# On-chip transposition of the last chunk's gram instead of the DRAM round trip, with a reordered plan and earlier splitting of the dense features

A Trainium2 kernel in raw Bass, reviewed for correctness before it was run.

## The reference

~~~python
import numpy as np
import jax
import jax.numpy as jnp
def _softmax(x, axis=-1):
    return jax.nn.softmax(x, axis=axis)
def _gelu(x):
    return jax.nn.gelu(x, approximate=True)
def _silu(x):
    return jax.nn.silu(x)
def _sigmoid(x):
    return jax.nn.sigmoid(x)
def _layernorm(x, axis=-1, eps=1e-05):
    m = jnp.mean(x, axis=axis, keepdims=True)
    v = jnp.var(x, axis=axis, keepdims=True)
    return (x - m) / jnp.sqrt(v + eps)
def _scatter_add(tgt, idx, src, axis=0):
    return tgt.at[idx].add(src)
def _segment_sum(src, seg, n):
    return jax.ops.segment_sum(src, seg, n)
kernel_name = 'mk_dlrm_tower_d1_rec_r8_4ed4d6'
def setup_inputs(seed: int=0):
    np.random.seed(seed)
    _w = jnp.asarray
    def _rec_inputs():
        import jax
        import jax.numpy as jnp
        _tk = jax.random.key(seed)
        ids = jnp.stack([jax.random.randint(jax.random.fold_in(_tk, 200 + f), (2048,), 0, v, jnp.int32) for f, v in enumerate([12500, 1000, 1250, 1000, 1000, 1000, 1000, 12500, 12500, 125000, 1000, 1250, 1000, 12500, 1000, 1250, 1000, 1000, 12500, 12500, 1000, 12500, 12500, 1000, 1250, 1000])], axis=1)
        tbl_0 = 0.05 * jax.random.normal(jax.random.fold_in(_tk, 500 + 0), (12500, 128), jnp.float32)
        tbl_1 = 0.05 * jax.random.normal(jax.random.fold_in(_tk, 500 + 1), (1000, 128), jnp.float32)
        tbl_2 = 0.05 * jax.random.normal(jax.random.fold_in(_tk, 500 + 2), (1250, 128), jnp.float32)
        tbl_3 = 0.05 * jax.random.normal(jax.random.fold_in(_tk, 500 + 3), (1000, 128), jnp.float32)
        tbl_4 = 0.05 * jax.random.normal(jax.random.fold_in(_tk, 500 + 4), (1000, 128), jnp.float32)
        tbl_5 = 0.05 * jax.random.normal(jax.random.fold_in(_tk, 500 + 5), (1000, 128), jnp.float32)
        tbl_6 = 0.05 * jax.random.normal(jax.random.fold_in(_tk, 500 + 6), (1000, 128), jnp.float32)
        tbl_7 = 0.05 * jax.random.normal(jax.random.fold_in(_tk, 500 + 7), (12500, 128), jnp.float32)
        tbl_8 = 0.05 * jax.random.normal(jax.random.fold_in(_tk, 500 + 8), (12500, 128), jnp.float32)
        tbl_9 = 0.05 * jax.random.normal(jax.random.fold_in(_tk, 500 + 9), (125000, 128), jnp.float32)
        tbl_10 = 0.05 * jax.random.normal(jax.random.fold_in(_tk, 500 + 10), (1000, 128), jnp.float32)
        tbl_11 = 0.05 * jax.random.normal(jax.random.fold_in(_tk, 500 + 11), (1250, 128), jnp.float32)
        tbl_12 = 0.05 * jax.random.normal(jax.random.fold_in(_tk, 500 + 12), (1000, 128), jnp.float32)
        tbl_13 = 0.05 * jax.random.normal(jax.random.fold_in(_tk, 500 + 13), (12500, 128), jnp.float32)
        tbl_14 = 0.05 * jax.random.normal(jax.random.fold_in(_tk, 500 + 14), (1000, 128), jnp.float32)
        tbl_15 = 0.05 * jax.random.normal(jax.random.fold_in(_tk, 500 + 15), (1250, 128), jnp.float32)
        tbl_16 = 0.05 * jax.random.normal(jax.random.fold_in(_tk, 500 + 16), (1000, 128), jnp.float32)
        tbl_17 = 0.05 * jax.random.normal(jax.random.fold_in(_tk, 500 + 17), (1000, 128), jnp.float32)
        tbl_18 = 0.05 * jax.random.normal(jax.random.fold_in(_tk, 500 + 18), (12500, 128), jnp.float32)
        tbl_19 = 0.05 * jax.random.normal(jax.random.fold_in(_tk, 500 + 19), (12500, 128), jnp.float32)
        tbl_20 = 0.05 * jax.random.normal(jax.random.fold_in(_tk, 500 + 20), (1000, 128), jnp.float32)
        tbl_21 = 0.05 * jax.random.normal(jax.random.fold_in(_tk, 500 + 21), (12500, 128), jnp.float32)
        tbl_22 = 0.05 * jax.random.normal(jax.random.fold_in(_tk, 500 + 22), (12500, 128), jnp.float32)
        tbl_23 = 0.05 * jax.random.normal(jax.random.fold_in(_tk, 500 + 23), (1000, 128), jnp.float32)
        tbl_24 = 0.05 * jax.random.normal(jax.random.fold_in(_tk, 500 + 24), (1250, 128), jnp.float32)
        tbl_25 = 0.05 * jax.random.normal(jax.random.fold_in(_tk, 500 + 25), (1000, 128), jnp.float32)
        _rk = jax.random.fold_in(_tk, 7)
        r_dense_features = -0.000520686 + 1.00062 * jax.random.normal(jax.random.fold_in(_rk, 101), (2048, 128), jnp.float32)
        W_top1 = 0.0405887 * jax.random.normal(jax.random.fold_in(_tk, 801), (607, 512), jnp.float32)
        W_top2 = 0.0441942 * jax.random.normal(jax.random.fold_in(_tk, 802), (512, 256), jnp.float32)
        W_top3 = 0.0625 * jax.random.normal(jax.random.fold_in(_tk, 803), (256, 1), jnp.float32)
        b_top1 = jnp.zeros((512,), jnp.float32)
        b_top2 = jnp.zeros((256,), jnp.float32)
        return (r_dense_features, ids, tbl_0, tbl_1, tbl_2, tbl_3, tbl_4, tbl_5, tbl_6, tbl_7, tbl_8, tbl_9, tbl_10, tbl_11, tbl_12, tbl_13, tbl_14, tbl_15, tbl_16, tbl_17, tbl_18, tbl_19, tbl_20, tbl_21, tbl_22, tbl_23, tbl_24, tbl_25, W_top1, b_top1, W_top2, b_top2, W_top3)
    r_dense_features, ids, tbl_0, tbl_1, tbl_2, tbl_3, tbl_4, tbl_5, tbl_6, tbl_7, tbl_8, tbl_9, tbl_10, tbl_11, tbl_12, tbl_13, tbl_14, tbl_15, tbl_16, tbl_17, tbl_18, tbl_19, tbl_20, tbl_21, tbl_22, tbl_23, tbl_24, tbl_25, W_top1, b_top1, W_top2, b_top2, W_top3 = _rec_inputs()
    def _L0_rec_setup():
        import jax, jax.numpy as jnp
        import numpy as np
        B, F, D = (2048, 26, 128)
        key = jax.random.key(seed)
        k1, k2 = jax.random.split(key)
        dense_features = jax.random.normal(k1, (B, D), dtype=jnp.float32)
        sparse_values = jax.random.normal(k2, (B, F, D), dtype=jnp.float32)
        return {'dense_features': dense_features, 'sparse_values': sparse_values}
    _L0_rec_all = _L0_rec_setup()
    _L0_rec_in = {k: v for k, v in _L0_rec_all.items() if k in ()}
    del _L0_rec_all
    return {'r_dense_features': r_dense_features, 'ids': ids, 'tbl_0': tbl_0, 'tbl_1': tbl_1, 'tbl_2': tbl_2, 'tbl_3': tbl_3, 'tbl_4': tbl_4, 'tbl_5': tbl_5, 'tbl_6': tbl_6, 'tbl_7': tbl_7, 'tbl_8': tbl_8, 'tbl_9': tbl_9, 'tbl_10': tbl_10, 'tbl_11': tbl_11, 'tbl_12': tbl_12, 'tbl_13': tbl_13, 'tbl_14': tbl_14, 'tbl_15': tbl_15, 'tbl_16': tbl_16, 'tbl_17': tbl_17, 'tbl_18': tbl_18, 'tbl_19': tbl_19, 'tbl_20': tbl_20, 'tbl_21': tbl_21, 'tbl_22': tbl_22, 'tbl_23': tbl_23, 'tbl_24': tbl_24, 'tbl_25': tbl_25, 'W_top1': W_top1, 'b_top1': b_top1, 'W_top2': W_top2, 'b_top2': b_top2, 'W_top3': W_top3}
def reference(r_dense_features, ids, tbl_0, tbl_1, tbl_2, tbl_3, tbl_4, tbl_5, tbl_6, tbl_7, tbl_8, tbl_9, tbl_10, tbl_11, tbl_12, tbl_13, tbl_14, tbl_15, tbl_16, tbl_17, tbl_18, tbl_19, tbl_20, tbl_21, tbl_22, tbl_23, tbl_24, tbl_25, W_top1, b_top1, W_top2, b_top2, W_top3):
    import jax
    import jax.numpy as jnp
    def _L0_rec_ref(dense_features, sparse_values):
        import jax, jax.numpy as jnp
        import numpy as np
        B, F, D = (2048, 26, 128)
        sd = jnp.einsum('bfd,bd->bf', sparse_values, dense_features)
        ss = jnp.einsum('bfd,bgd->bfg', sparse_values, sparse_values)
        iu, ju = jnp.triu_indices(F, k=1)
        pairs = ss[:, iu, ju]
        return jnp.concatenate([dense_features, sd, pairs], axis=1)
    e = jnp.stack([tbl_0[ids[:, 0]], tbl_1[ids[:, 1]], tbl_2[ids[:, 2]], tbl_3[ids[:, 3]], tbl_4[ids[:, 4]], tbl_5[ids[:, 5]], tbl_6[ids[:, 6]], tbl_7[ids[:, 7]], tbl_8[ids[:, 8]], tbl_9[ids[:, 9]], tbl_10[ids[:, 10]], tbl_11[ids[:, 11]], tbl_12[ids[:, 12]], tbl_13[ids[:, 13]], tbl_14[ids[:, 14]], tbl_15[ids[:, 15]], tbl_16[ids[:, 16]], tbl_17[ids[:, 17]], tbl_18[ids[:, 18]], tbl_19[ids[:, 19]], tbl_20[ids[:, 20]], tbl_21[ids[:, 21]], tbl_22[ids[:, 22]], tbl_23[ids[:, 23]], tbl_24[ids[:, 24]], tbl_25[ids[:, 25]]], axis=1)
    z = _L0_rec_ref(r_dense_features, e)
    z = z.reshape(z.shape[0], -1)
    h = jnp.concatenate([z, r_dense_features], axis=1)
    h = jnp.maximum(h @ W_top1 + b_top1, 0.0)
    h = jnp.maximum(h @ W_top2 + b_top2, 0.0)
    y = h @ W_top3
    return y
_drawn_inputs = setup_inputs
def setup_inputs(seed=0):
    import zlib
    import numpy as np
    out = dict(_drawn_inputs(seed))
    spreads = {'b_top1': (0.0, 0.1), 'b_top2': (0.0, 0.1)}
    factors = {}
    for name, (base, spread) in spreads.items():
        noise = np.random.default_rng([zlib.crc32(name.encode()), seed]).standard_normal(out[name].shape)
        drawn = base * np.exp(spread * noise) if base else spread * noise
        out[name] = jnp.asarray(drawn.astype(out[name].dtype))
    for name, factor in factors.items():
        out[name] = (out[name] * factor).astype(out[name].dtype)
    return out
~~~

## The kernel before

This version passed the check below.

~~~python
from contextlib import ExitStack
from itertools import accumulate
import concourse.bass as bass
from concourse import mybir
B, F, D = 2048, 26, 128
H1, H2 = 512, 256
NPAIR = F * (F - 1) // 2
ONE_HOT = (1, 3, 4, 5, 6, 10, 12, 14, 16)
ROWS = 1000
GATHERED = tuple(f for f in range(F) if f not in ONE_HOT)
NO, NG = len(ONE_HOT), len(GATHERED)
COLUMNS = GATHERED + ONE_HOT
CH = 256
NCH = B // CH
TILES = CH // 128
GROUPS = CH // 4
FW = F + 1
KT = 8
KP = ROWS // KT
SPLIT = KP // 16 * 16
TILE_W = 128 * FW
ET_TILES = 3
PHASE = (
    "O4 Z0 Z1 G4 G5 G6 G7 X0 Z2 W0 T0 O5 K0 T1 D0 D1 O6 K1 D2 D3 T2 D4 D5 O7 K2 T3 D6 D7 D8 O8 T4 M0 G0 "
    "G1 G2 G3 T5 O0 T6 Y0 O1 T7 O2 T8 O3 T9").split()
LAST = (
    "O4 Z0 Z1 G4 G5 G6 G7 X0 Z2 W0 T0 O5 K0 T1 D0 D1 O6 K1 D2 D3 T2 D4 D5 O7 K2 T3 D6 D7 D8 O8 T4 M0 G0 "
    "G1 G2 G3 T5 T6 Y0 T7 T8 T9").split()
TAIL = (
    "Z0 Z1 Z2 G4 G5 G6 G7 W0 X0 D0 D1 D2 D3 D4 D5 D6 D7 D8 K0 K1 K2 M0 Y0").split()
END = (
    "X0 Z0 K0 Z1 K1 Z2 K2 M0 Y0").split()
AHEAD = 4
LAST_WRITES, LAST_READS = ("SSAA", "SASASASAS")
G_STEPS = 8
def later(kind, n):
    if kind == "O" and n < AHEAD:
        return 1
    if kind in "ZXKMY":
        return -2
    return -1 if kind in "WDZXKMYy" or kind == "G" and n >= G_STEPS // 2 else 0
PLAN = [(step[0].upper(), p + later(step[0], int(step[1:])), int(step[1:])) for p in range(-1, NCH + 2)
        for step in (PHASE if p < NCH - 1 else LAST if p < NCH else TAIL if p == NCH else END)
        if 0 <= p + later(step[0], int(step[1:])) < NCH]
SIZES = (4, 4, 3, 3, 3)
FIELD_AT = list(accumulate(SIZES, initial=0))
TR_TABLES = max(SIZES)
TR_HALF = len(SIZES)
TR_SLOTS = TILES * TR_HALF
PAIRS = (NO + 1) // 2
G_BANKS = 4
G_GROUPS = GROUPS // G_BANKS
ID_RING = 2
OH_RING = 14
ROW_RING = 6
STAGES = 6
def ends_pair(n):
    return n % 2 == 1 or n == NO - 1
STARTED = [x for x in PLAN if x[0] == "T" or x[0] == "O" and x[2] % 2 == 0]
SLOT = {x: i for i, x in enumerate(STARTED)}
EMPTIED = {(kind, c, n - n % 2 if kind == "O" else n): i for i, (kind, c, n) in enumerate(
    x for x in PLAN if x[0] == "T" or x[0] == "O" and ends_pair(x[2]))}
BLOCKS = ((6, 4, 0, 0), (14, 4, 0, 80), (10, 4, 1, 0), (0, 2, 1, 64), (22, 2, 1, 116), (24, 2, 1, 124),
          (2, 2, 2, 0), (4, 2, 2, 48), (18, 4, 2, 92))
KZ = 3
ZW = KZ * 128
W_READY = 1 + 2 * (KZ + 2)
BIAS_ROW = ZW - 1
QUARTERS = 4
ET_BANKS = 4
LANDED = [16 * sum(block[2] == part for block in BLOCKS) for part in range(KZ)]
def z_inputs():
    rows = [-1] * ZW
    for i0, n, part, at in BLOCKS:
        for j in range(i0 + 1, FW):
            for i in range(i0, i0 + n):
                r = part * 128 + at + (j - i0 - 1) * n + i - i0
                if j == F:
                    rows[r] = D + COLUMNS[i]
                elif j > i:
                    a, b = sorted((COLUMNS[i], COLUMNS[j]))
                    rows[r] = D + F + a * (F - 1) - a * (a - 1) // 2 + b - a - 1
    return rows
def rows_use(c, n):
    i = c * TR_SLOTS + n
    landed = sum(16 * SIZES[j % TR_HALF] for j in range(i % ROW_RING, i + 1, ROW_RING))
    return i % ROW_RING, landed
def wait(eng, sem, value):
    if value > 0:
        eng.wait_ge(sem, value)
def dlrm_tower(nc, dense_t, ids_gather, ids_one_hot, tables, w1_dense, w1_z, w2, b2, w3, out):
    f32, f32r, i32 = mybir.dt.float32, mybir.dt.float32r, mybir.dt.int32
    ALU, ACT = mybir.AluOpType, mybir.ActivationFunctionType
    ctx = ExitStack()
    with ctx:
        def sb(name, shape, dt=f32):
            return ctx.enter_context(nc.sbuf_tensor(name, shape, dt))
        def banks(name, n):
            return [ctx.enter_context(nc.psum_tensor(f"{name}{i}", [128, 512], f32)) for i in range(n)]
        def sem(name):
            return ctx.enter_context(nc.semaphore(name))
        ident = sb("ident", [128, 128])
        first_row = sb("first_row", [128, 1])
        table_hi = sb("table_hi", [128, NO, KT, D], f32r)
        table_lo = sb("table_lo", [128, NO, KT, D], f32r)
        idx = sb("idx", [128, NCH * TILES * NG], i32)
        rows = sb("rows", [128, ROW_RING, TR_TABLES, D])
        idb = sb("idb", [128, ID_RING, 2, CH], i32)
        one_hot = sb("one_hot", [128, OH_RING, CH], f32r)
        xt = [sb(f"xt{i}", [128, CH]) for i in range(2)]
        et = sb("et", [128, ET_TILES * TILE_W])
        gram = sb("gram", [128, GROUPS * F])
        zt_raw = sb("zt_raw", [128, KZ, CH])
        x_parts = [sb(f"x_{part}", [128, CH], f32r) for part in ("hi", "lo")]
        zt_parts = [sb(f"zt_{part}", [128, KZ, CH], f32r) for part in ("hi", "lo")]
        h1_parts = [sb(f"h1_{part}", [128, H1 // 128, CH], f32r) for part in ("hi", "lo")]
        h2 = sb("h2", [128, H2 // 128, CH])
        y = h2[0:1, 0, :]
        spare = et[:, (ET_TILES - 1) * TILE_W:]
        raw = sb("raw", [128, 2560])
        W = KT * D
        staging = [spare[:, i * W:(i + 1) * W] for i in range(3)] + [raw[:, 0:W], raw[:, W:2 * W], gram[:, 0:W]]
        table = [staging[n % STAGES].rearrange("p (k d) -> p k d", k=KT) for n in range(NO)]
        flat_h2, flat_z = [t[:, :, :].rearrange("p a b -> p (a b)") for t in (h2, zt_raw)]
        w1_raw = [flat_h2, flat_z[:, 0:H1], raw[:, 0:H1], raw[:, H1:2 * H1]]
        w1_again = raw[:, 2 * H1:3 * H1]
        w2_raw = raw[:, 3 * H1:5 * H1]
        w1_parts = [sb(f"w1_{part}", [128, 1 + KZ, H1], f32r) for part in ("hi", "lo")]
        w2_parts = [sb(f"w2_{part}", [128, H1 // 128, H2], f32r) for part in ("hi", "lo")]
        w3s = sb("w3s", [128, H2 // 128])
        b2s = sb("b2s", [128, H2 // 128])
        gram_rows = nc.dram_tensor("gram_rows", (F, F, QUARTERS, GROUPS), f32).ap()
        et_ps = banks("et_ps", ET_BANKS)
        g_ps = banks("g_ps", 2)
        m_ps = banks("m_ps", 2)
        idx_in = [sem(f"idx_in{i}") for i in range(2)]
        idb_in = [sem(f"idb_in{i}") for i in range(ID_RING)]
        table_in = [sem(f"table_in{n}") for n in range(NO)]
        xt_in = [sem(f"xt_in{i}") for i in range(2)]
        w_in = [sem(f"w_in{i}") for i in range(KZ + 3)]
        consts = sem("consts")
        table_hi_done = sem("table_hi_done")
        table_lo_done = sem("table_lo_done")
        w_ready = sem("w_ready")
        one_set = sem("one_set")
        z_in = [sem(f"z_in{n}") for n in range(KZ)]
        written = sem("written")
        g_cleared = sem("g_cleared")
        rows_in = [sem(f"rows_in{j}") for j in range(ROW_RING)]
        oh_ready = sem("oh_ready")
        oh_used = sem("oh_used")
        t_done = sem("t_done")
        et_copied = sem("et_copied")
        xt_copied = sem("xt_copied")
        g_done = sem("g_done")
        g_copied = sem("g_copied")
        zt_hi_done = sem("zt_hi_done")
        zt_split = sem("zt_split")
        x_hi_done = sem("x_hi_done")
        x_split = sem("x_split")
        h1_sums = sem("h1_sums")
        h1_hi_done = sem("h1_hi_done")
        h1_split = sem("h1_split")
        h2_sums = sem("h2_sums")
        h2_done = sem("h2_done")
        y_sums = sem("y_sums")
        y_copied = sem("y_copied")
        y_out = sem("y_out")
        waits_apart = sem("waits_apart")
        block = ctx.enter_context(nc.Block())
        def apart(eng):
            eng.sem_inc(waits_apart, 1)
        def et_tile(tile):
            return et[:, tile % ET_TILES * TILE_W:(tile % ET_TILES + 1) * TILE_W]
        def et_fields(tile, f, n):
            return et_tile(tile).rearrange("d (b f) -> d f b", f=FW)[:, f:f + n, :]
        def write_gram(eng, c, name):
            writes = [q for q in range(QUARTERS) if name == (LAST_WRITES[q] if c == NCH - 1 else "S")]
            if writes:
                eng.wait_ge(g_copied, (c + 1) * G_BANKS)
                for part in range(KZ):
                    wait(eng, z_in[part], c * LANDED[part])
            for q in writes:
                src = gram[32 * q + 1:32 * q + FW, :].rearrange("j (i g) -> j i g", i=F)
                eng.dma_start(gram_rows[:, :, q, :], src).then_inc(written, 16)
        def read_block(eng, c, n, name):
            i0, width, part, at = BLOCKS[n]
            if name == (LAST_READS[n] if c == NCH - 1 else "S"):
                eng.wait_ge(written, (c + 1) * 16 * QUARTERS)
                wait(eng, zt_split, c * KZ)
                if part == KZ - 1:
                    eng.wait_ge(one_set, 1)
                src = gram_rows[i0:F, i0:i0 + width].rearrange("j i q g -> j i (q g)")
                eng.dma_start(zt_raw[at:at + width * (F - i0), part, :], src).then_inc(z_in[part], 16)
        @block.sync
        def _(sp):
            def load_ids(pair):
                c, i = divmod(pair, PAIRS)
                before, half = divmod(pair - ID_RING, PAIRS)
                wait(sp, oh_ready, (before * NO + min(2 * half + 2, NO)) * KT)
                n = min(2, NO - 2 * i)
                src = ids_one_hot[c:c + 1, 2 * i:2 * i + n, :]
                sp.dma_start(idb[:, pair % ID_RING, 0:n, :], src.broadcast_to([128, n, CH]))\
                    .then_inc(idb_in[pair % ID_RING], 16)
            def load_dense(c):
                wait(sp, xt_copied, c - 1)
                wait(sp, x_split, c - 1)
                sp.dma_start(xt[c % 2][:, :], dense_t[:, c * CH:(c + 1) * CH]).then_inc(xt_in[c % 2], 16)
            first = TILES * NG
            sp.dma_start(idx[:, 0:first], ids_gather[:, 0:first]).then_inc(idx_in[0], 16)
            load_ids(0)
            for n, f in enumerate(ONE_HOT):
                if n >= STAGES:
                    sp.wait_ge(table_lo_done, n - STAGES + 1)
                src = tables[f].rearrange("(p k) d -> p k d", k=KT)
                sp.dma_start(table[n][0:SPLIT], src[0:SPLIT]).then_inc(table_in[n], 16)
                sp.dma_start(table[n][SPLIT:KP], src[SPLIT:KP]).then_inc(table_in[n], 16)
                if n == 1:
                    load_ids(1)
                if n == 4:
                    load_dense(0)
                if n in (5, 7, NO - 1):
                    load_ids({5: 2, 7: 3}.get(n, PAIRS - 1))
            loaded = PAIRS
            sp.dma_start(idx[:, first:], ids_gather[:, first:]).then_inc(idx_in[1], 16)
            load_dense(1)
            sp.wait_ge(table_lo_done, 5)
            sp.dma_start(w1_raw[0], w1_dense[0:D, :]).then_inc(w_in[0], 16)
            sp.dma_start(w1_again, w1_dense[D:, :]).then_inc(w_in[0], 16)
            for k in range(KZ):
                sp.dma_start(w1_raw[1 + k], w1_z[k * 128:(k + 1) * 128, :]).then_inc(w_in[1 + k], 16)
            sp.dma_start(w2_raw.rearrange("p (k n) -> p k n", n=H2), w2.rearrange("(k p) n -> p k n", p=128))\
                .then_inc(w_in[KZ + 1], 16)
            sp.dma_start(b2s[:, :], b2).then_inc(w_in[KZ + 2], 16)
            sp.dma_start(w3s[:, :], w3).then_inc(w_in[KZ + 2], 16)
            for kind, c, n in PLAN:
                if kind == "O" and ends_pair(n):
                    pair = c * PAIRS + n // 2 + ID_RING
                    if loaded <= pair < NCH * PAIRS:
                        load_ids(pair)
                        if pair % PAIRS == 0 and pair // PAIRS >= 2:
                            load_dense(pair // PAIRS)
                if kind == "W":
                    write_gram(sp, c, "S")
                if kind == "D":
                    read_block(sp, c, n, "S")
        @block.gpsimd
        def _(pool):
            nc.gpsimd.memset(ident[:, :], 0.0).then_inc(consts, 1)
            nc.gpsimd.iota(first_row[:, :], [[0, 1]], base=0, channel_multiplier=KT,
                           allow_small_or_imprecise_dtypes=True).then_inc(consts, 1)
            pool.wait_ge(consts, 2)
            nc.gpsimd.affine_select(out=ident[:, :], in_=ident[:, :], compare_op=ALU.not_equal, fill=1.0,
                                    base=0, pattern=[[-1, 128]], channel_multiplier=1).then_inc(consts, 1)
            pool.wait_ge(idx_in[0], 16)
            for i in range(NCH * TR_SLOTS):
                if i == TR_SLOTS:
                    pool.wait_ge(idx_in[1], 16)
                wait(pool, t_done, i - ROW_RING + 1)
                apart(pool)
                tile, j = divmod(i, TR_HALF)
                for n in range(SIZES[j]):
                    k = FIELD_AT[j] + n
                    nc.gpsimd.indirect_dma_start(
                        out=rows[:, i % ROW_RING, n, :], out_offset=None, in_=tables[GATHERED[k]],
                        in_offset=bass.IndirectOffsetOnAxis(idx[:, tile * NG + k:tile * NG + k + 1], 0))\
                        .then_inc(rows_in[i % ROW_RING], 16)
        @block.scalar
        def _(act):
            def table_hi_part(n):
                act.wait_ge(table_in[n], 32)
                nc.scalar.copy(table_hi[0:KP, n], table[n][0:KP]).then_inc(table_hi_done, 1)
            for n in range(STAGES):
                table_hi_part(n)
            for kind, c, n in PLAN:
                if kind == "O" and n == 0:
                    wait(act, g_done, (c - 1) * G_BANKS + G_BANKS // 2)
                    if c == 1:
                        act.wait_ge(table_lo_done, NO)
                    act.wait_ge(xt_in[c % 2], (c // 2 + 1) * 16)
                    for t in range(TILES):
                        last = nc.scalar.copy(et_fields(TILES * c + t, F, 1)[:, 0, :].rearrange("d (q g) -> d q g", q=4),
                                              xt[c % 2][:, :].rearrange("d (q t g) -> d t q g", q=4, t=TILES)[:, t])
                    last.then_inc(xt_copied, 1)
                if kind == "O" and ends_pair(n):
                    act.wait_ge(oh_used, (c * NO + n + 1) * KT)
                    held = n % 2 + 1
                    src = et_ps[SLOT["O", c, n - n % 2] % ET_BANKS][:, 0:held * CH]\
                        .rearrange("d (f t b) -> d t f b", f=held, t=TILES)
                    for t in range(TILES):
                        last = nc.scalar.copy(et_fields(TILES * c + t, NG + n - n % 2, held), src[:, t])
                    last.then_inc(et_copied, 1)
                if kind == "O" and c == 0 and n + STAGES < NO:
                    table_hi_part(n + STAGES)
                if kind == "T":
                    act.wait_ge(t_done, c * TR_SLOTS + n + 1)
                    tile, j = divmod(c * TR_SLOTS + n, TR_HALF)
                    src = et_ps[SLOT["T", c, n] % ET_BANKS][:, 0:SIZES[j] * 128]
                    nc.scalar.copy(et_fields(tile, FIELD_AT[j], SIZES[j]),
                                   src.rearrange("d (f b) -> d f b", f=SIZES[j])).then_inc(et_copied, 1)
                if kind == "G" and n % 2 == 1:
                    bank = n // 2
                    act.wait_ge(g_done, c * G_BANKS + bank + 1)
                    if c == 0 and n == 1:
                        act.wait_ge(table_lo_done, NO)
                    if c > 0 and n == 1:
                        act.wait_ge(written, c * 16 * QUARTERS)
                    dst = gram[:, :].rearrange("p (f g) -> p g f", f=F)[:, bank * G_GROUPS:(bank + 1) * G_GROUPS, :]
                    src = g_ps[bank % 2][:, 0:G_GROUPS * F].rearrange("p (g f) -> p g f", f=F)
                    nc.scalar.copy(dst, src).then_inc(g_copied, 1)
                if kind == "W":
                    write_gram(act, c, "A")
                if kind == "D":
                    read_block(act, c, n, "A")
                if kind == "Z":
                    act.wait_ge(z_in[n], (c + 1) * LANDED[n])
                    if c == 0:
                        act.wait_ge(w_ready, W_READY)
                    wait(act, h1_sums, 2 * c)
                    nc.scalar.copy(zt_parts[0][:, n, :], zt_raw[:, n, :]).then_inc(zt_hi_done, 1)
                if kind == "K" and n == KZ - 1:
                    if c == 0:
                        act.wait_ge(w_ready, W_READY)
                        act.wait_ge(w_in[KZ + 2], 32)
                    wait(act, h2_sums, c)
                    for half in range(2):
                        act.wait_ge(h1_sums, 2 * c + half + 1)
                        nc.scalar.activation(h1_parts[0][:, 2 * half:2 * half + 2, :],
                                             m_ps[half][:, :].rearrange("p (m b) -> p m b", m=2), ACT.Relu)\
                            .then_inc(h1_hi_done, 1)
                if kind == "M":
                    act.wait_ge(h2_sums, c + 1)
                    wait(act, y_out, c * 16)
                    for m in range(2):
                        last = nc.scalar.activation(h2[:, m, :], m_ps[0][:, m * CH:(m + 1) * CH], ACT.Relu,
                                                    bias=b2s[:, m:m + 1])
                    last.then_inc(h2_done, 1)
                if kind == "Y":
                    act.wait_ge(y_sums, c + 1)
                    nc.scalar.copy(y, m_ps[1][0:1, 0:CH]).then_inc(y_copied, 1)
                    act.wait_ge(y_copied, c + 1)
                    act.dma_start(out[:, c * CH:(c + 1) * CH], y).then_inc(y_out, 16)
            act.wait_ge(y_out, NCH * 16)
        @block.vector
        def _(dve):
            for bank in g_ps:
                nc.vector.memset(bank[:, 0:G_GROUPS * F], 0.0).then_inc(g_cleared, 1)
            def split_parts(parts, src, hi_done, count, done):
                hi, lo = parts
                nc.vector.tensor_copy(hi, src).then_inc(hi_done, 1)
                dve.wait_ge(hi_done, count)
                nc.vector.tensor_tensor(lo, src, hi.bitcast(f32), ALU.subtract).then_inc(done, 1)
            def table_lo_part(n):
                dve.wait_ge(table_hi_done, n + 1)
                nc.vector.tensor_tensor(table_lo[0:KP, n], table[n][0:KP], table_hi[0:KP, n].bitcast(f32),
                                        ALU.subtract).then_inc(table_lo_done, 1)
            def build(unit):
                c, n = divmod(unit, NO)
                pair = c * PAIRS + n // 2
                if n % 2 == 0:
                    dve.wait_ge(idb_in[pair % ID_RING], (pair // ID_RING + 1) * 16)
                for k in range(KT):
                    at = unit * KT + k
                    wait(dve, oh_used, at - OH_RING + 1)
                    nc.vector.tensor_scalar(one_hot[0:KP, at % OH_RING, :], idb[0:KP, pair % ID_RING, n % 2, :],
                                            first_row[0:KP, 0:1], float(k), ALU.subtract, ALU.is_equal)\
                        .then_inc(oh_ready, 1)
                if unit + 1 < NO:
                    table_lo_part(unit + 1)
            def split_x(c):
                wait(dve, h1_sums, 2 * c)
                dve.wait_ge(xt_in[c % 2], (c // 2 + 1) * 16)
                split_parts([t[:, :] for t in x_parts], xt[c % 2][:, :], x_hi_done, c + 1, x_split)
            def split_weights(k):
                if k == 0:
                    dve.wait_ge(w_in[0], 32)
                    nc.vector.tensor_tensor(w1_raw[0], w1_raw[0], w1_again, ALU.add).then_inc(w_ready, 1)
                    dve.wait_ge(w_ready, 1)
                else:
                    dve.wait_ge(w_in[k], 16)
                if k <= KZ:
                    split_parts([t[:, k, :] for t in w1_parts], w1_raw[k], w_ready, 2 * k + 2, w_ready)
                else:
                    split_parts([t[:, :, :] for t in w2_parts], w2_raw.rearrange("p (k n) -> p k n", n=H2),
                                w_ready, 2 * k + 2, w_ready)
            nc.vector.memset(zt_raw[96:128, KZ - 1, :], 1.0).then_inc(one_set, 1)
            dve.wait_ge(consts, 3)
            table_lo_part(0)
            build(0)
            for kind, c, n in PLAN:
                if kind == "O" and c * NO + n + 1 < NCH * NO:
                    build(c * NO + n + 1)
                    if c == 1 and n < KZ + 2:
                        split_weights(n)
                if kind == "G" and c == 0 and n == G_STEPS - 1:
                    split_x(0)
                if kind == "Z":
                    dve.wait_ge(zt_hi_done, c * KZ + n + 1)
                    nc.vector.tensor_tensor(zt_parts[1][:, n, :], zt_raw[:, n, :], zt_parts[0][:, n, :].bitcast(f32),
                                            ALU.subtract).then_inc(zt_split, 1)
                if kind == "K" and n == KZ - 1:
                    for half in range(2):
                        dve.wait_ge(h1_hi_done, 2 * c + half + 1)
                        hi, lo = [t[:, 2 * half:2 * half + 2, :] for t in h1_parts]
                        nc.vector.scalar_tensor_tensor(lo, m_ps[half][:, :].rearrange("p (m b) -> p m b", m=2), 0.0,
                                                       hi.bitcast(f32), ALU.max, ALU.subtract).then_inc(h1_split, 1)
                    if c + 1 < NCH:
                        split_x(c + 1)
        @block.tensor
        def _(pe):
            pe.wait_ge(consts, 3)
            def first_layer(c, k):
                for m in range(4):
                    for a, b in ((0, 0), (1, 0), (0, 1)):
                        rhs = zt_parts[b][:, k - 1, :] if k else x_parts[b][:, :]
                        last = nc.tensor.matmul(m_ps[m // 2][:, m % 2 * CH:(m % 2 + 1) * CH],
                                                w1_parts[a][:, k, m * 128:(m + 1) * 128], rhs,
                                                start=k == m % 2 == 0 and (a, b) == (0, 0),
                                                stop=k == KZ and m % 2 == 1 and (a, b) == (0, 1))
                    if k == KZ and m % 2 == 1:
                        last.then_inc(h1_sums, 1)
            for kind, c, n in PLAN:
                if (kind == "T" or kind == "O" and n % 2 == 0) and SLOT[kind, c, n] >= ET_BANKS:
                    pe.wait_ge(et_copied, EMPTIED[STARTED[SLOT[kind, c, n] - ET_BANKS]] + 1)
                if kind == "T":
                    place, landed = rows_use(c, n)
                    ps = et_ps[SLOT["T", c, n] % ET_BANKS]
                    pe.wait_ge(rows_in[place], landed)
                    for k in range(SIZES[n % TR_HALF]):
                        last = nc.tensor.transpose(ps[:, k * 128:(k + 1) * 128], rows[:, place, k, :], ident[:, :])
                    last.then_inc(t_done, 1)
                if kind == "O":
                    ps = et_ps[SLOT["O", c, n - n % 2] % ET_BANKS]
                    for k in range(KT):
                        at = (c * NO + n) * KT + k
                        pe.wait_ge(oh_ready, at + 1)
                        for part in (table_hi, table_lo):
                            last = nc.tensor.matmul(ps[:, n % 2 * CH:(n % 2 + 1) * CH], part[0:KP, n, k, :],
                                                    one_hot[0:KP, at % OH_RING, :], start=k == 0 and part is table_hi,
                                                    stop=k == KT - 1 and part is table_lo)
                        last.then_inc(oh_used, 1)
                if kind == "G":
                    bank = n // 2
                    if c == 0 and n == 0:
                        pe.wait_ge(g_cleared, 2)
                    if n % (G_STEPS // 2) == 0:
                        slot = (n // (G_STEPS // 2) + 1) * TR_HALF - 1
                        pe.wait_ge(et_copied, max(EMPTIED["T", c, slot], EMPTIED["O", c, (NO - 1) // 2 * 2]) + 1)
                        pe.wait_ge(xt_copied, c + 1)
                    if n % 2 == 0:
                        wait(pe, g_copied, c * G_BANKS + bank - 1)
                    e = et_tile(TILES * c + n // (G_STEPS // 2))
                    for i in range(GROUPS // G_STEPS):
                        grp = n * GROUPS // G_STEPS + i
                        for q in range(4):
                            at, col = (32 * q + grp % 32) * FW, grp % G_GROUPS * F
                            last = nc.tensor.matmul(g_ps[bank % 2][32 * q:32 * q + FW, col:col + F], e[:, at:at + FW],
                                                    e[:, at:at + F], start=True, stop=True)
                    if n % 2 == 1:
                        last.then_inc(g_done, 1)
                if kind == "X":
                    if c == 0:
                        pe.wait_ge(w_ready, W_READY)
                    pe.wait_ge(x_split, c + 1)
                    wait(pe, h1_split, 2 * c)
                    wait(pe, y_copied, c)
                    first_layer(c, 0)
                if kind == "K":
                    pe.wait_ge(zt_split, c * KZ + n + 1)
                    first_layer(c, n + 1)
                if kind == "M":
                    for m in range(2):
                        for k in range(4):
                            if m == 0 and k == 0:
                                pe.wait_ge(h1_split, 2 * c + 1)
                            if m == 0 and k == 2:
                                pe.wait_ge(h1_split, 2 * c + 2)
                            for a, b in ((0, 0), (1, 0), (0, 1)):
                                last = nc.tensor.matmul(m_ps[0][:, m * CH:(m + 1) * CH],
                                                        w2_parts[a][:, k, m * 128:(m + 1) * 128],
                                                        h1_parts[b][:, k, :],
                                                        start=k == 0 and (a, b) == (0, 0),
                                                        stop=k == 3 and (a, b) == (0, 1))
                    last.then_inc(h2_sums, 1)
                if kind == "Y":
                    pe.wait_ge(h2_done, c + 1)
                    for k in range(H2 // 128):
                        last = nc.tensor.matmul(m_ps[1][0:1, 0:CH], w3s[:, k:k + 1], h2[:, k, :],
                                                start=k == 0, stop=k == H2 // 128 - 1)
                    last.then_inc(y_sums, 1)
def kernel(**inputs):
    import numpy as np
    import concourse.bacc as bacc
    from concourse.bass_utils import run_bass_kernel_spmd
    nc = bacc.Bacc("TRN2", target_bir_lowering=False, num_devices=1)
    arrays = {}
    def give(name, a):
        a = np.ascontiguousarray(a)
        arrays[name] = a
        return nc.dram_tensor(name, a.shape, mybir.dt.from_np(a.dtype), kind="ExternalInput").ap()
    ids = np.asarray(inputs["ids"])
    gather = ids[:, list(GATHERED)].reshape(NCH, QUARTERS, TILES, 32, NG).transpose(1, 3, 0, 2, 4)\
        .reshape(128, NCH * TILES * NG)
    one_hot = ids[:, list(ONE_HOT)].reshape(NCH, QUARTERS, TILES, 32, NO).transpose(0, 4, 2, 1, 3).reshape(NCH, NO, CH)
    w1 = np.asarray(inputs["W_top1"])
    z_rows = np.array(z_inputs())
    w1_z = np.zeros((ZW, H1), w1.dtype)
    w1_z[z_rows >= 0] = w1[z_rows[z_rows >= 0]]
    w1_z[BIAS_ROW] = np.asarray(inputs["b_top1"])
    args = [
        give("dense_t", np.asarray(inputs["r_dense_features"]).T),
        give("ids_gather", gather),
        give("ids_one_hot", one_hot),
        [give(f"tbl_{f}_in", np.asarray(inputs[f"tbl_{f}"])) for f in range(F)],
        give("w1_dense", np.concatenate([w1[:D], w1[D + F + NPAIR:]])),
        give("w1_z", w1_z),
        give("w2", np.asarray(inputs["W_top2"])),
        give("b2", np.asarray(inputs["b_top2"]).reshape(H2 // 128, 128).T),
        give("w3", np.asarray(inputs["W_top3"]).reshape(H2 // 128, 128).T),
    ]
    out = nc.dram_tensor("out", (1, B), mybir.dt.float32, kind="ExternalOutput").ap()
    dlrm_tower(nc, *args, out)
    r = run_bass_kernel_spmd(nc, [arrays], core_ids=[0])
    return r.results[0]["out"].reshape(B, 1)
~~~

## The change

The last chunk has nothing left to hide its trip through `gram_rows` in DRAM. Its gram is therefore turned on chip: TensorE transposes `gram` into `et_ps` (step A), ScalarE and VectorE copy the pieces in block order into the unused `et` slot `turned`, and TensorE transposes that into `g_ps` (step V), from which the hi and lo parts are made directly.
The phases are reordered so that the gram, first-layer and one-hot work of neighbouring chunks interleave more finely, and the separate END phase disappears.
`split_x` now waits only for the dense part of the first layer through `x_used`, so the next chunk's dense features are ready earlier.

~~~diff
--- before.py
+++ after.py
@@ -20,28 +20,25 @@
 SPLIT = KP // 16 * 16
 TILE_W = 128 * FW
 ET_TILES = 3
 PHASE = (
-    "O4 Z0 Z1 G4 G5 G6 G7 X0 Z2 W0 T0 O5 K0 T1 D0 D1 O6 K1 D2 D3 T2 D4 D5 O7 K2 T3 D6 D7 D8 O8 T4 M0 G0 "
-    "G1 G2 G3 T5 O0 T6 Y0 O1 T7 O2 T8 O3 T9").split()
+    "O4 Z0 Z1 G4 X0 G5 T0 O5 G6 Z2 K0 T1 G7 W0 O6 K1 T2 O7 D0 D1 D2 T3 D3 D4 D5 O8 T4 D6 D7 D8 K2 G0 O0 "
+    "G1 M0 G2 T5 Y0 G3 T6 O1 T7 O2 T8 O3 T9").split()
 LAST = (
-    "O4 Z0 Z1 G4 G5 G6 G7 X0 Z2 W0 T0 O5 K0 T1 D0 D1 O6 K1 D2 D3 T2 D4 D5 O7 K2 T3 D6 D7 D8 O8 T4 M0 G0 "
-    "G1 G2 G3 T5 T6 Y0 T7 T8 T9").split()
+    "O4 Z0 Z1 G4 X0 G5 T0 O5 G6 Z2 K0 T1 G7 W0 O6 K1 T2 O7 D0 D1 D2 T3 D3 D4 D5 O8 T4 D6 D7 D8 K2 G0 T5 "
+    "G1 M0 G2 T6 Y0 G3 z0 z1 x0 k0 T7 z2 k1 k2 T8 m0 y0 T9").split()
 TAIL = (
-    "Z0 Z1 Z2 G4 G5 G6 G7 W0 X0 D0 D1 D2 D3 D4 D5 D6 D7 D8 K0 K1 K2 M0 Y0").split()
-END = (
-    "X0 Z0 K0 Z1 K1 Z2 K2 M0 Y0").split()
+    "G4 G5 x0 G6 G7 A0 A1 A2 A3 V0 A4 A5 z0 V1 A6 V2 z1 k0 z2 k1 k2 m0 y0").split()
 AHEAD = 4
-LAST_WRITES, LAST_READS = ("SSAA", "SASASASAS")
 G_STEPS = 8
 def later(kind, n):
     if kind == "O" and n < AHEAD:
         return 1
     if kind in "ZXKMY":
         return -2
-    return -1 if kind in "WDZXKMYy" or kind == "G" and n >= G_STEPS // 2 else 0
-PLAN = [(step[0].upper(), p + later(step[0], int(step[1:])), int(step[1:])) for p in range(-1, NCH + 2)
-        for step in (PHASE if p < NCH - 1 else LAST if p < NCH else TAIL if p == NCH else END)
+    return -1 if kind in "WDAVZXKMYzxkmy" or kind == "G" and n >= G_STEPS // 2 else 0
+PLAN = [(step[0].upper(), p + later(step[0], int(step[1:])), int(step[1:])) for p in range(-1, NCH + 1)
+        for step in (PHASE if p < NCH - 1 else LAST if p < NCH else TAIL)
         if 0 <= p + later(step[0], int(step[1:])) < NCH]
 SIZES = (4, 4, 3, 3, 3)
 FIELD_AT = list(accumulate(SIZES, initial=0))
 TR_TABLES = max(SIZES)
@@ -65,11 +62,16 @@
 KZ = 3
 ZW = KZ * 128
 W_READY = 1 + 2 * (KZ + 2)
 BIAS_ROW = ZW - 1
+BLOCKS_END = ZW - 4
 QUARTERS = 4
 ET_BANKS = 4
 LANDED = [16 * sum(block[2] == part for block in BLOCKS) for part in range(KZ)]
+LAST_GROUPS = (((6, 7, 8, 9), (0,), "A"), ((14, 15, 16, 17), (1,), "V"), ((10, 11, 12, 13), (2,), "A"),
+               ((0, 1, 22, 23), (3, 4), "V"), ((24, 25, 2, 3), (5, 6), "V"), ((4, 5), (7,), "A"),
+               ((18, 19, 20, 21), (8,), "V"))
+LAST_OF_PART = (1, 4, 6)
 def z_inputs():
     rows = [-1] * ZW
     for i0, n, part, at in BLOCKS:
         for j in range(i0 + 1, FW):
@@ -143,8 +145,13 @@
         table_lo_done = sem("table_lo_done")
         w_ready = sem("w_ready")
         one_set = sem("one_set")
         z_in = [sem(f"z_in{n}") for n in range(KZ)]
+        a_done = sem("a_done")
+        a_copied_act = sem("a_copied_act")
+        a_copied_dve = sem("a_copied_dve")
+        ones_turned = sem("ones_turned")
+        v_done = sem("v_done")
         written = sem("written")
         g_cleared = sem("g_cleared")
         rows_in = [sem(f"rows_in{j}") for j in range(ROW_RING)]
         oh_ready = sem("oh_ready")
@@ -157,8 +164,9 @@
         zt_hi_done = sem("zt_hi_done")
         zt_split = sem("zt_split")
         x_hi_done = sem("x_hi_done")
         x_split = sem("x_split")
+        x_used = sem("x_used")
         h1_sums = sem("h1_sums")
         h1_hi_done = sem("h1_hi_done")
         h1_split = sem("h1_split")
         h2_sums = sem("h2_sums")
@@ -173,26 +181,41 @@
         def et_tile(tile):
             return et[:, tile % ET_TILES * TILE_W:(tile % ET_TILES + 1) * TILE_W]
         def et_fields(tile, f, n):
             return et_tile(tile).rearrange("d (b f) -> d f b", f=FW)[:, f:f + n, :]
-        def write_gram(eng, c, name):
-            writes = [q for q in range(QUARTERS) if name == (LAST_WRITES[q] if c == NCH - 1 else "S")]
-            if writes:
-                eng.wait_ge(g_copied, (c + 1) * G_BANKS)
-                for part in range(KZ):
-                    wait(eng, z_in[part], c * LANDED[part])
-            for q in writes:
+        def write_gram(eng, c):
+            eng.wait_ge(g_copied, (c + 1) * G_BANKS)
+            for part in range(KZ):
+                wait(eng, z_in[part], c * LANDED[part])
+            for q in range(QUARTERS):
                 src = gram[32 * q + 1:32 * q + FW, :].rearrange("j (i g) -> j i g", i=F)
                 eng.dma_start(gram_rows[:, :, q, :], src).then_inc(written, 16)
-        def read_block(eng, c, n, name):
+        def read_block(eng, c, n):
             i0, width, part, at = BLOCKS[n]
-            if name == (LAST_READS[n] if c == NCH - 1 else "S"):
-                eng.wait_ge(written, (c + 1) * 16 * QUARTERS)
-                wait(eng, zt_split, c * KZ)
-                if part == KZ - 1:
-                    eng.wait_ge(one_set, 1)
-                src = gram_rows[i0:F, i0:i0 + width].rearrange("j i q g -> j i (q g)")
-                eng.dma_start(zt_raw[at:at + width * (F - i0), part, :], src).then_inc(z_in[part], 16)
+            eng.wait_ge(written, (c + 1) * 16 * QUARTERS)
+            wait(eng, zt_split, c * KZ)
+            if part == KZ - 1:
+                eng.wait_ge(one_set, 1)
+            src = gram_rows[i0:F, i0:i0 + width].rearrange("j i q g -> j i (q g)")
+            eng.dma_start(zt_raw[at:at + width * (F - i0), part, :], src).then_inc(z_in[part], 16)
+        turned = et_tile(TILES * NCH - 3)[0:GROUPS, 0:QUARTERS * ZW].rearrange("g (q r) -> g q r", q=QUARTERS)
+        def last_z(part):
+            return g_ps[part // 2][:, part % 2 * CH:(part % 2 + 1) * CH]
+        def a_copies(name, n):
+            return sum(who == name for _, _, who in LAST_GROUPS[:n + 1])
+        def await_turned(eng, n):
+            wait(eng, a_copied_act, a_copies("A", n))
+            wait(eng, a_copied_dve, a_copies("V", n))
+        def copy_group(copy, n, done):
+            columns, blocks, _ = LAST_GROUPS[n]
+            for block in blocks:
+                i0, width, part, at = BLOCKS[block]
+                src = et_ps[n % ET_BANKS][0:GROUPS, columns.index(i0) * 128:(columns.index(i0) + width) * 128]\
+                    .rearrange("g (i q j) -> g q j i", i=width, q=QUARTERS)[:, :, i0 + 1:FW, :]
+                rows_at = part * 128 + at
+                last = copy(turned[:, :, rows_at:rows_at + width * (F - i0)]
+                            .rearrange("g q (j i) -> g q j i", i=width), src)
+            last.then_inc(done, 1)
         @block.sync
         def _(sp):
             def load_ids(pair):
                 c, i = divmod(pair, PAIRS)
@@ -237,14 +260,14 @@
                 if kind == "O" and ends_pair(n):
                     pair = c * PAIRS + n // 2 + ID_RING
                     if loaded <= pair < NCH * PAIRS:
                         load_ids(pair)
-                        if pair % PAIRS == 0 and pair // PAIRS >= 2:
-                            load_dense(pair // PAIRS)
+                if kind == "O" and n == 6 and 1 <= c < NCH - 1:
+                    load_dense(c + 1)
                 if kind == "W":
-                    write_gram(sp, c, "S")
+                    write_gram(sp, c)
                 if kind == "D":
-                    read_block(sp, c, n, "S")
+                    read_block(sp, c, n)
         @block.gpsimd
         def _(pool):
             nc.gpsimd.memset(ident[:, :], 0.0).then_inc(consts, 1)
             nc.gpsimd.iota(first_row[:, :], [[0, 1]], base=0, channel_multiplier=KT,
@@ -272,9 +295,9 @@
                 nc.scalar.copy(table_hi[0:KP, n], table[n][0:KP]).then_inc(table_hi_done, 1)
             for n in range(STAGES):
                 table_hi_part(n)
             for kind, c, n in PLAN:
-                if kind == "O" and n == 0:
+                if kind == "O" and n == 1:
                     wait(act, g_done, (c - 1) * G_BANKS + G_BANKS // 2)
                     if c == 1:
                         act.wait_ge(table_lo_done, NO)
                     act.wait_ge(xt_in[c % 2], (c // 2 + 1) * 16)
@@ -307,18 +330,21 @@
                         act.wait_ge(written, c * 16 * QUARTERS)
                     dst = gram[:, :].rearrange("p (f g) -> p g f", f=F)[:, bank * G_GROUPS:(bank + 1) * G_GROUPS, :]
                     src = g_ps[bank % 2][:, 0:G_GROUPS * F].rearrange("p (g f) -> p g f", f=F)
                     nc.scalar.copy(dst, src).then_inc(g_copied, 1)
-                if kind == "W":
-                    write_gram(act, c, "A")
-                if kind == "D":
-                    read_block(act, c, n, "A")
+                if kind == "A" and LAST_GROUPS[n][2] == "A":
+                    act.wait_ge(a_done, n + 1)
+                    copy_group(nc.scalar.copy, n, a_copied_act)
                 if kind == "Z":
-                    act.wait_ge(z_in[n], (c + 1) * LANDED[n])
+                    if c == NCH - 1:
+                        act.wait_ge(v_done, n + 1)
+                    else:
+                        act.wait_ge(z_in[n], (c + 1) * LANDED[n])
                     if c == 0:
                         act.wait_ge(w_ready, W_READY)
                     wait(act, h1_sums, 2 * c)
-                    nc.scalar.copy(zt_parts[0][:, n, :], zt_raw[:, n, :]).then_inc(zt_hi_done, 1)
+                    src = last_z(n) if c == NCH - 1 else zt_raw[:, n, :]
+                    nc.scalar.copy(zt_parts[0][:, n, :], src).then_inc(zt_hi_done, 1)
                 if kind == "K" and n == KZ - 1:
                     if c == 0:
                         act.wait_ge(w_ready, W_READY)
                         act.wait_ge(w_in[KZ + 2], 32)
@@ -367,9 +393,9 @@
                         .then_inc(oh_ready, 1)
                 if unit + 1 < NO:
                     table_lo_part(unit + 1)
             def split_x(c):
-                wait(dve, h1_sums, 2 * c)
+                wait(dve, x_used, c)
                 dve.wait_ge(xt_in[c % 2], (c // 2 + 1) * 16)
                 split_parts([t[:, :] for t in x_parts], xt[c % 2][:, :], x_hi_done, c + 1, x_split)
             def split_weights(k):
                 if k == 0:
@@ -393,20 +419,27 @@
                     if c == 1 and n < KZ + 2:
                         split_weights(n)
                 if kind == "G" and c == 0 and n == G_STEPS - 1:
                     split_x(0)
+                if kind == "K" and n == 0 and c + 1 < NCH:
+                    split_x(c + 1)
                 if kind == "Z":
                     dve.wait_ge(zt_hi_done, c * KZ + n + 1)
-                    nc.vector.tensor_tensor(zt_parts[1][:, n, :], zt_raw[:, n, :], zt_parts[0][:, n, :].bitcast(f32),
+                    src = last_z(n) if c == NCH - 1 else zt_raw[:, n, :]
+                    nc.vector.tensor_tensor(zt_parts[1][:, n, :], src, zt_parts[0][:, n, :].bitcast(f32),
                                             ALU.subtract).then_inc(zt_split, 1)
+                if kind == "A" and n == 0:
+                    dve.wait_ge(a_done, 1)
+                    nc.vector.memset(turned[:, :, BLOCKS_END:ZW], 1.0).then_inc(ones_turned, 1)
+                if kind == "A" and LAST_GROUPS[n][2] == "V":
+                    dve.wait_ge(a_done, n + 1)
+                    copy_group(nc.vector.tensor_copy, n, a_copied_dve)
                 if kind == "K" and n == KZ - 1:
                     for half in range(2):
                         dve.wait_ge(h1_hi_done, 2 * c + half + 1)
                         hi, lo = [t[:, 2 * half:2 * half + 2, :] for t in h1_parts]
                         nc.vector.scalar_tensor_tensor(lo, m_ps[half][:, :].rearrange("p (m b) -> p m b", m=2), 0.0,
                                                        hi.bitcast(f32), ALU.max, ALU.subtract).then_inc(h1_split, 1)
-                    if c + 1 < NCH:
-                        split_x(c + 1)
         @block.tensor
         def _(pe):
             pe.wait_ge(consts, 3)
             def first_layer(c, k):
@@ -418,8 +451,10 @@
                                                 start=k == m % 2 == 0 and (a, b) == (0, 0),
                                                 stop=k == KZ and m % 2 == 1 and (a, b) == (0, 1))
                     if k == KZ and m % 2 == 1:
                         last.then_inc(h1_sums, 1)
+                if k == 0:
+                    last.then_inc(x_used, 1)
             for kind, c, n in PLAN:
                 if (kind == "T" or kind == "O" and n % 2 == 0) and SLOT[kind, c, n] >= ET_BANKS:
                     pe.wait_ge(et_copied, EMPTIED[STARTED[SLOT[kind, c, n] - ET_BANKS]] + 1)
                 if kind == "T":
@@ -457,8 +492,24 @@
                             last = nc.tensor.matmul(g_ps[bank % 2][32 * q:32 * q + FW, col:col + F], e[:, at:at + FW],
                                                     e[:, at:at + F], start=True, stop=True)
                     if n % 2 == 1:
                         last.then_inc(g_done, 1)
+                if kind == "A":
+                    pe.wait_ge(g_copied, NCH * G_BANKS)
+                    if n >= ET_BANKS:
+                        await_turned(pe, n - ET_BANKS)
+                    for k, i in enumerate(LAST_GROUPS[n][0]):
+                        last = nc.tensor.transpose(et_ps[n % ET_BANKS][0:GROUPS, k * 128:(k + 1) * 128],
+                                                   gram[:, i * GROUPS:(i + 1) * GROUPS], ident[:, :])
+                    last.then_inc(a_done, 1)
+                if kind == "V":
+                    await_turned(pe, LAST_OF_PART[n])
+                    if n == KZ - 1:
+                        pe.wait_ge(ones_turned, 1)
+                    for q in range(QUARTERS):
+                        last = nc.tensor.transpose(last_z(n)[:, q * GROUPS:(q + 1) * GROUPS],
+                                                   turned[:, q, n * 128:(n + 1) * 128], ident[0:GROUPS, 0:GROUPS])
+                    last.then_inc(v_done, 1)
                 if kind == "X":
                     if c == 0:
                         pe.wait_ge(w_ready, W_READY)
                     pe.wait_ge(x_split, c + 1)
~~~

## The check

The check is the build for the chip, then a run in the instruction-level simulator with its race detector on. The run must end, and the outputs must be finite and agree with the reference within bounds. The ways it can end:

A. it passes
B. a data race: two accesses to the same memory (SBUF, PSUM or DRAM) that nothing orders, a PSUM bank conflict among them
C. a semaphore race: a wait that different increments can meet, or an increment or clear that is not ordered with a wait and can change what the wait sees
D. deadlock or hang: instructions wait on each other for ever, whether the build finds the cycle, the simulator stops, or the run times out
E. NaN or inf turns up in an output or on the way
F. wrong values: finite, but they differ from the reference by more than the check allows
G. a read of memory that was never written or still holds another tile's data, or an access out of bounds
H. the build refuses the kernel: no space, an operand or instruction that the hardware rules do not allow, or a check of the builder such as low-precision accumulation
I. the chip stops the program with an error

## The review, before the run

**PSUM banks in the tail (least trust).** `last_z(part)` is `g_ps[part // 2][:, part % 2 * CH:...]`. Parts 0 and 1 are therefore the two halves of one bank, `g_ps[0]`, across all 128 partitions.

- PE's tail order is A0 A1 A2 A3 V0 A4 A5 V1 A6 V2. V1 writes columns 256:512 of `g_ps[0]`.
- V1 waits only on `await_turned(pe, LAST_OF_PART[1])`, which is group 4: `a_copied_act >= 2` (groups 0, 2) and `a_copied_dve >= 3` (groups 1, 3, 4).
- ACT runs A0, A2, A5, z0. Its z0 reads `g_ps[0]` columns 0:256 after `v_done >= 1`. The two ACT increments that V1 needs come from A0 and A2, so V1 may run during z0.
- DVE's z0 also reads that bank, and it follows the group 4 copy, so the third DVE increment does not cover it either.
- Neither `zt_hi_done` nor `zt_split` is waited on before V1. Its position after `z0` in `TAIL` orders nothing across engines.
- The next step repeats the pattern: ACT's z1 reads `g_ps[0]` after `v_done >= 2` while DVE's z0 may still be reading it.

The bytes are disjoint, so a byte-level view sees no hazard. The Trainium skill's PSUM page says that two engines on one bank and quadrant collide even at disjoint columns. A rough estimate starts V1 as DVE finishes group 4, about when ACT leaves A5 for z0, so real overlap is likely. Other PSUM reuse in this kernel is handed over by whole bank: `m_ps[half]`, `g_ps[bank % 2]` and the four `et_ps`.

**`et_ps` in step A: safe.** A0 to A3 wait for `g_copied` 32, which ACT reaches after its T9 copy. A4, A5 and A6 wait for groups 0, 1 and 2, the previous users of their banks.

**`turned`: safe.** It is et slot 13 % 3 = 1. The last chunk uses tiles 14 and 15, slots 2 and 0. Tile 13's last readers, G4 to G7 of chunk 6, precede `a_done` on PE. ACT and DVE write disjoint columns.

**Coverage and layout: safe.**
- Part 0 is 80+48 rows, part 1 is 64+52+8+4, and part 2 is 48+44+32 plus four ones from 380. All 384 columns are written.
- V2 waits for `ones_turned`.
- Row `at+(j-i0-1)*width+i-i0` and column `q*64+g` match the DRAM path.
- `LAST_OF_PART` (1, 4, 6) covers the blocks of each part.

**Uninitialised gram rows: safe.** Partitions 27–31 of each quadrant hold the zeros of the initial `g_ps` memset.

**Dense features: safe.** `x_used` rises once per `first_layer(c, 0)`, and `split_x(c)` waits for c. `load_dense(c + 1)` at O6, for c from 1 to 6, loads chunks 2 to 7 and waits until chunk c-1 has been copied and split. That split is at K0 of chunk c-2 (chunk 0's is at its G7), earlier in the same phase. The ACT copy at O1 still precedes the first pair's write to `et`.

**DRAM path for chunks 0 to 6: safe.** ACT's G1 of chunk 7 waits for `written` 448, which is 7 × 64. Dropping chunk 7's writes leaves no wait unmet.

**Deadlock: none found.** Each wait refers to the same or an earlier plan step. In the tail, V2 needs DVE's A6, which follows DVE's z0. That needs ACT's z0, which needs only A5, V0 and `h1_sums` 14. In LAST, K0 of chunk 5 splits x for chunk 6 before `x0`, and `k0` splits chunk 7.

**Semaphores: safe.** ACT and DVE count on separate `a_copied_*`, and each new semaphore has one incrementing engine.

**Build: safe.** Patterns have three free dimensions, the DVE subtraction has one PSUM input, and the transposes are fp32 to fp32 with `ident[0:64, 0:64]` matching 64 partitions.

**Numerics: safe.** The turned values are plain fp32 transposes and copies of the same gram.

Chances: A 22%, B 66%, C 2%, D 3%, E 1%, F 2%, G 1%, H 2%, I 1%.

Forecast: B.

## The result

The version failed with a data race.

~~~text
PsumBankConflict: PSUM bank conflict (core 0): PE WRITE(g_ps0) and the earlier Activation READ(g_ps0) both use PSUM bank 4, partitions 0-31, and nothing orders them: the earlier instruction is Activation instruction #284 and engine PE is only synchronized with Activation instructions through #282. Two engines may not access one 2048-byte PSUM bank within the same 32-partition quadrant at the same time, reads included and whether or not their bytes overlap (here partitions 0-127 on Activation and 0-127 on PE): the bank is one single-ported RAM per partition and the hardware does not arbitrate. On trn2 the NEFF runs to completion and NRT reports TRAINIUM_NC_ERROR_TYPE_PSUM_COLLISION (NRT_EXEC_COMPLETED_WITH_ERR, code 1004), a colliding read can return corrupted data and a colliding Activation or DVE write is mostly dropped; measured for every pairing of a PE write, an Activation read or write and a DVE read or write in one block, clean across quadrants and across banks. Order the two with a semaphore wait, or put them on different banks. (neuron-cc's scheduler fences such pairs, in a pass concourse does not run; Tile serializes the accesses to each PSUM bank.)
Prior Instruction I-1982 : ACT TensorCopy wait:S[h1_sums]>=14 out=[dt.float32r@zt_hi_set:[[768, 128], [1, 256]]] in=[dt.float32@g_ps0_set:[[512, 128], [1, 256]]]  update:S[zt_hi_done]++1
Current Instruction I-8302 :  PE Matmult wait:S[a_copied_dve]>=3 out=[dt.float32@g_ps0_set+256:[[512, 128], [1, 64]]] in=[dt.float32@ident_set:[[128, 64], [1, 64]], dt.float32@et_set+3584:[[10368, 64], [1, 128]]] start_tensor_calc=True stop_tensor_calc=True is_transpose=True tile_size=(64, 128) tile_position=(0, 0) 
~~~

## The repair

A later version passed the same check. Against the failing version:

~~~diff
--- before.py
+++ after.py
@@ -199,7 +199,7 @@
             eng.dma_start(zt_raw[at:at + width * (F - i0), part, :], src).then_inc(z_in[part], 16)
         turned = et_tile(TILES * NCH - 3)[0:GROUPS, 0:QUARTERS * ZW].rearrange("g (q r) -> g q r", q=QUARTERS)
         def last_z(part):
-            return g_ps[part // 2][:, part % 2 * CH:(part % 2 + 1) * CH]
+            return (g_ps + et_ps[ET_BANKS - 1:])[part][:, 0:CH]
         def a_copies(name, n):
             return sum(who == name for _, _, who in LAST_GROUPS[:n + 1])
         def await_turned(eng, n):
~~~

## Why

The fault is the bank layout in `last_z`: `return g_ps[part // 2][:, part % 2 * CH:(part % 2 + 1) * CH]`. Parts 0 and 1 of the last chunk's z share the bank `g_ps[0]`, in columns 0:256 and 256:512, across all 128 partitions. Before the change, the Z step read its source from `zt_raw` in SBUF, where no bank rule applied.

The message names both sides. The PE write goes to `g_ps0_set+256` and waits on `a_copied_dve` >= 3. It reads `et_set+3584`, which is slot 1 (3456) plus 128, so q = 0 and rows 128:256 of `turned`. That is the first transpose of V1. The Activation read has `h1_sums` >= 14 = 2 * 7 and writes the first 256 columns of `zt_hi`. That is z0 of chunk 7.

Nothing orders z0 before V1:

- V1 runs `await_turned(pe, LAST_OF_PART[n])` with group 4, hence `a_copied_act` >= 2 (groups 0 and 2) and `a_copied_dve` >= 3 (groups 1, 3 and 4).
- ACT runs the copies of groups 0, 2 and 5, then z0. Two increments prove ACT finished only through group 2's copy.
- The message says PE is synchronized with Activation through #282 while the read is #284. This fits A2, A5 and z0 if only the copies are counted; the numbering itself is not explained.
- z0 reports through `zt_hi_done`, on which PE never waits. DVE reports through `zt_split`, on which PE waits only at K, which for this chunk comes after V1.

V1 does follow `z0` in `TAIL`, but each engine takes only its own steps from that list.

By the same reading, two more pairs were open: V1 against DVE's read of part 0, and ACT's z1 against that same DVE read. The third DVE increment comes from group 4, before DVE's z0, and `v_done` >= 2, which rests on that same increment, says nothing about DVE's z0. The message reports neither pair, and no run shown tested them.

The repair changes one line: `return (g_ps + et_ps[ET_BANKS - 1:])[part][:, 0:CH]`. Part 0 takes `g_ps[0]`, part 1 takes `g_ps[1]`, and part 2 takes `et_ps[3]`, so each part has a bank of its own. Within one bank the order is complete: V writes it, ACT waits on `v_done`, and DVE waits on `zt_hi_done`. The other two pairs vanish as well.

The new tenants are covered by waits that already existed:

- `g_ps[1]` is free because A0 waits for `g_copied` at `NCH * G_BANKS`, that is 32.
- `et_ps[3]` was last used by group 3, because groups 4, 5 and 6 take banks 0, 1 and 2. V2 waits for all four DVE copies, group 3's among them.

So this is a cure: it removes the sharing itself, and the later version passed the same check. The `x_used` handover, the moved `load_dense`, the shift of the dense copy to O1 and the removal of END have no part in the fault, and the repair leaves them alone.

The evidence does not settle how far the two accesses would overlap in time. The message establishes only that nothing orders them.

## On a chip

Yes, whenever the two accesses meet in time: the PSUM page of the Trainium skill reports, measured on trn2, that a TensorE write and a ScalarE read in one bank and quadrant raise `PSUM_COLLISION` even at disjoint columns. The run then ends with status 1004, and the read, here the hi part of the last chunk's z, can return wrong data. Whether they do meet in a given run is a matter of timing that nothing shown settles.

## The review in hindsight

The review was right in letter and in place. The deciding step was counting what V1's wait covers: "The two ACT increments that V1 needs come from A0 and A2, so V1 may run during z0." It then refused to take the position after `z0` in `TAIL` as an order, and it treated the bank, not the columns, as the shared resource. The tool named the same PE write and the same Activation read.

One sentence claims more than was worked out: "so real overlap is likely". No durations are shown, and the checker's message needs none. The two DVE pairs it listed follow from the code but were not confirmed by the run.

## What to carry to other kernels

When operands move from SBUF into PSUM, list for every bank all engines that touch any column of it, and ask which semaphore wait orders each pair of accesses from different engines; disjoint column halves of a bank do not help within one quadrant. A wait on a counter that one compute engine raises says nothing of that engine's instructions after the increment it counts, so enumerate the other engine's instructions in order and see whether the last reader comes after that increment. Position in a plan shared by several engines orders nothing between them. If a bank is idle by that time, giving each value its own bank may need no new wait; check that the waits already there cover the bank's earlier users and any later one.
